# A change to a kernel

A Trainium2 kernel in Tile for eight cores. Each change is traced through the code before it is run; then its result is given, and at the end why.

## The inputs

From the reference program:

~~~python
kernel_name = 'mk_sandwich_d2_jaxref_r8_561d0c'
~~~

The reference program's inputs, by name, type and shape, before any split over the cores:

~~~text
L0_attn_x: bfloat16 [16, 512, 128]
L0_attn_q_w: bfloat16 [128, 128]
L0_attn_k_w: bfloat16 [128, 128]
L0_attn_v_w: bfloat16 [128, 128]
L0_attn_out_w: bfloat16 [128, 128]
L0_attn_out_b: bfloat16 [128]
L0_ffn_w1_w: bfloat16 [512, 128]
L0_ffn_w1_s: bfloat16 [512]
L0_ffn_w2_w: bfloat16 [512, 128]
L0_ffn_w2_s: bfloat16 [512]
L0_ffn_h1_w: bfloat16 [512, 512]
L0_ffn_h1_s: bfloat16 [512]
L0_ffn_h2_w: bfloat16 [512, 512]
L0_ffn_h2_s: bfloat16 [512]
L0_ffn_w3_w: bfloat16 [128, 512]
L0_ffn_w3_s: bfloat16 [128]
L1_attn_w_qkv: bfloat16 [128, 384]
L1_attn_w_out: bfloat16 [128, 128]
L1_ffn_gate_w: bfloat16 [8, 128]
L1_ffn_shared_gate: bfloat16 [256, 128]
L1_ffn_shared_up: bfloat16 [256, 128]
L1_ffn_shared_down: bfloat16 [128, 256]
L1_ffn_r_gate: bfloat16 [8, 256, 128]
L1_ffn_r_up: bfloat16 [8, 256, 128]
L1_ffn_r_down: bfloat16 [8, 128, 256]
~~~

## The kernel

This version passes the check below. Parts that the changes do not touch are left out, as marked.

~~~python
import numpy as np
from concourse import mybir
f16 = mybir.dt.float16
f32 = mybir.dt.float32
bf16 = mybir.dt.bfloat16
AF = mybir.ActivationFunctionType
ALU = mybir.AluOpType
AX = mybir.AxisListType
EPS = 1e-5
SCALE = 1.0 / np.sqrt(8.0)
def input_shard_spec():
    return {"L0_attn_x": (("core_a", "core_b", "hbm"), None, None)}
# ... lines 13 to 34 left out
                V2[j, a] = -im; V2[j, b] = im
                Q2[j, a] = -im; Q2[j, b] = im
                T1[j, a] = 2 / 16 * cos(r)
                T1[j, b] = -2 / 16 * sin(r)
                T2[j, a] = -2 / 16 * sin(r)
                T2[j, b] = 2 / 16 * cos(r)
    return K1, K2, V1, V2, Q1, Q2, T1, T2
def kernel(tc, ins, outs):
    nc = tc.nc
    out = outs[0]
    K1, K2, V1, V2, Q1, Q2, T1, T2 = _dft_consts()
    ident_np = np.eye(128)
    triu = np.triu(np.ones((128, 128)))
    blob = np.concatenate(
        [ident_np, np.eye(128) - 1.0 / 128, triu, np.ones((128, 384)), K1, K2, V1, V2, Q1, Q2, T1, T2], axis=1
    ).astype(np.float16)
    cblob = nc.inline_tensor(blob, name="cblob")
    p = np.arange(128)
    small = np.zeros((128, 16), np.float32)
    for a in range(2):
        small[:, a] = ((p % 32) // 8 == a)
        small[:, 2 + a] = ((p % 32) == 16 + a)
    small[:, 4] = -0.5
    small[:, 8:16] = np.arange(8)[None, :]
    sblob = nc.inline_tensor(small, name="sblob")
    from contextlib import ExitStack
    with ExitStack() as es:
        _body(tc, nc, ins, out, cblob, sblob, es)
LAT = 90.0
TBL = 1290.0
# ... lines 65 to 72 stand in the diff
        self.t = None
        self.left = 0
        self.slot = None
    def __getitem__(self, i):
        return self.t[i]
class Op:
    __slots__ = ("i", "alts", "fn", "deps", "users", "lts", "lat", "tbl", "lock", "chunk", "cp", "ready", "nd", "end", "bias", "stage", "islock", "cols", "cw")
class Rec:
    def __init__(self):
        self.ops = []
        self.lastw = {}
        self.readers = {}
        self.avail = {}
        self.stage = "proj"
    def op(self, eng, cost, fn, r=(), w=(), lat=0.0, tbl=None, lock=None, chunk=0, bias=0.0, cols=0, cw=1.0):
        o = Op()
        o.i = len(self.ops)
        o.alts = eng if isinstance(eng, list) else [(eng, cost)]
        o.fn, o.lat, o.tbl, o.lock, o.chunk, o.bias = fn, lat, tbl, lock, chunk, bias
        o.users = []
        o.ready = 0.0
        o.islock = bias > 0.0
        o.cols, o.cw = cols, cw
        o.stage = self.stage
        deps = set()
        for k in r:
            if k in self.lastw:
                deps.add(self.lastw[k])
            o.ready = max(o.ready, self.avail.get(k, 0.0))
        for k in w:
            if k in self.lastw:
                deps.add(self.lastw[k])
            deps.update(self.readers.get(k, ()))
        for k in r:
            self.readers.setdefault(k, []).append(o)
        for k in w:
            self.lastw[k] = o
            self.readers[k] = []
        deps.discard(o)
        o.deps = deps
        o.nd = len(deps)
        for d in deps:
            d.users.append(o)
        lts = []
        for k in list(r) + list(w):
            lt = k if isinstance(k, LT) else (k[0] if isinstance(k, tuple) and isinstance(k[0], LT) else None)
            if lt is not None and lt.bufs is not None and lt not in lts:
                lts.append(lt)
        o.lts = lts
        for lt in lts:
            lt.left += 1
        self.ops.append(o)
        return o
ENGS = ("PE", "ACT", "DVE", "POOL", "SP")
def priorities(rec):
    for o in reversed(rec.ops):
        c = min(c for _, c in o.alts) + o.lat + o.cols * COLR
        o.cp = c + max((u.cp + LAT for u in o.users), default=0.0)
    return [o.cp - ALPHA * o.chunk + o.bias + BIAS.get(o.stage, 0.0) for o in rec.ops]
def schedule(rec, prio, pick, stats=None):
# ... lines 133 to 141 left out
    order = []
    tbl, lock = "exp", None
    kindlive = {k: 0 for k in CAPS}
# ... lines 145 to 148 left out
    def group(lt):
        g = "ps" if lt.kind in ("S", "T", "M") else (lt.kind or lt.name)
        if g not in slots:
            slots[g] = [0.0] * (PSTOT if g == "ps" else CAPS[lt.kind] if lt.kind else lt.bufs)
        return slots[g]
    def can_alloc(o):
        need, kneed = {}, {}
        for lt in o.lts:
# ... lines 157 to 161 left out
            if lt.kind in ("S", "T", "M"):
                if lock is not None and not o.islock:
                    free -= 2
                kneed[lt.kind] = kneed.get(lt.kind, 0) + 1
                if kindlive[lt.kind] + kneed[lt.kind] > CAPS[lt.kind]:
# ... lines 167 to 173 left out
    while n < len(ops):
# ... lines 175 to 178 left out
        if idle:
            for o in pend:
                if ready[o.i] > now:
                    continue
                es = [(e, c) for e, c in alts[o.i] if e in idle]
                if not es:
                    continue
                e, c = min(es, key=lambda t: t[1])
                if e == "ACT" and lock is not None and (o.tbl == "exp" or (o.tbl == "gelu" and o.lock[0] != lock)):
# ... lines 188 to 192 left out
        if started is not None:
            o = started
            for lt in o.lts:
                if lt not in alive:
# ... lines 197 to 199 left out
                    lt.slot = min(range(len(sl)), key=lambda z: sl[z])
                    sl[lt.slot] = INF
                    relat[lt] = 0.0
                    if lt.kind in ("S", "T", "M"):
                        kindlive[lt.kind] += 1
# ... lines 205 to 209 left out
            if e == "PE":
                tick = int((now + T0) // TICK)
                full = min(1.0, max(0.0, (ham.get(tick - 1, 0.0) - 2700.0) / 800.0))
                c = o.cols * (COLR + full * (COLF - COLR)) + c
                x = now + T0
                rate = o.cols / c if c else 0.0
                while x < now + T0 + c - 1e-6:
                    tk = int((x + 1e-6) // TICK)
                    y = min(now + T0 + c, (tk + 1) * TICK)
                    ham[tk] = ham.get(tk, 0.0) + (y - x) * rate * o.cw
# ... lines 220 to 225 left out
            order.append((o, e))
            if stats is not None:
                stats.setdefault("tl", []).append((now, fin, e, o))
            for lt in o.lts:
                nleft[lt] -= 1
                relat[lt] = max(relat[lt], done + LAT)
                if nleft[lt] == 0:
                    group(lt)[lt.slot] = relat[lt]
                    if lt.kind in ("S", "T", "M"):
                        heapq.heappush(releases, (relat[lt], lt.kind))
            pend.remove(o)
            for u in o.users:
                nd[u.i] -= 1
                same = u.alts[0][0] == e and len(u.alts) == 1
                ready[u.i] = max(ready[u.i], done + (50.0 if same and e != "PE" else 0.0 if same else LAT))
                if nd[u.i] == 0:
                    pend.append(u)
            pend.sort(key=key)
            n += 1
            continue
        cand = [t for t in tfree.values() if t > now]
        cand += [ready[o.i] for o in pend if ready[o.i] > now]
        cand += [f for sl in slots.values() for f in sl if now < f < INF]
        if not cand:
            raise RuntimeError("schedule is stuck: %d of %d" % (n, len(ops)))
        now = min(cand)
    if stats is not None:
        stats.update(end=end, busy=busy)
    return order
def record(K, chunks):
    R = Rec()
    op = R.op
    for name, (t,) in AVAIL.items():
        R.avail[K[name]] = t
    R.avail[(K["xb"], 0)] = 3000.0
    R.avail[(K["xb"], 1)] = 5200.0
    xb, x, xo, sm, ident = K["xb"], K["x"], K["xo"], K["sm"], K["idt"]
    chunk_of = {t: q for q, ts in enumerate(chunks) for t in ts}
    last_q = len(chunks) - 1
    def ident_ap():
        return K["idt"][:, 0:128]
# ... lines 267 to 272 stand in the diff
        junk = LT([128, 128], bf16, "junk", bufs=2)
        def fn(nc, e):
            if e is nc.scalar:
                for i, s_ in enumerate(srcs):
                    bias = {} if zero_mean else dict(bias=K["mub"][:, tiles[i]:tiles[i] + 1])
                    nc.scalar.activation(junk[:], s_(), AF.Square, scale=RS128 if zero_mean else -RS128, accum_out=mv[:, i, 1:2], **bias)
                return
            for st, s_ in zip(sts, srcs):
                nc.vector.bn_stats(out=st[:], in_=s_())
            for i, st in enumerate(sts):
                nc.vector.bn_aggr(out=mv[:, i, :], in_=st[:])
        n = len(srcs)
        alts = [("DVE", 402 if n == 1 else 280 * n + 60)]
        if zero_mean and q in ACTST:
            alts.append(("ACT", 270 * n))
        if tiles is not None and q in ACTPRE:
            alts.append(("ACT", 400 * n))
        op(alts, 0, fn, r=list(keys) + ([K["mub"]] if tiles is not None else []), w=[(mv, i) for i in range(n)] + sts + [junk], chunk=q)
    def rstd_op(q, mv, n, t0=0):
        ve = LT([128, 4], f32, "ve", bufs=8)
        rs = LT([128, 4], f32, "rs", bufs=12)
        def fn(nc, e):
            nc.gpsimd.tensor_tensor(out=ve[:, 0:n], in0=mv[:, t0:t0 + n, 1], in1=K["epsT"][:].to_broadcast([128, n]), op=ALU.add)
            nc.gpsimd.tensor_tensor(out=rs[:, 0:n], in0=ve[:, 0:n], in1=sm[:, 4:5].to_broadcast([128, n]), op=ALU.pow)
        op("POOL", 595 + 160 * n, fn, r=[(mv, t0 + i) for i in range(n)] + [sm], w=[rs, ve], chunk=q)
        return rs
    def pre_ln_T(q, tiles, dst, dkeys, src, skey, fast, evac="ACT"):
        n = len(tiles)
        first = src is xb
        if first:
# ... lines 303 to 320 left out
        for i, t in enumerate(tiles):
            xn = LT([128, 128], f16, "xn", bufs=10)
# ... lines 323 to 326 left out
        pt = psm("M", (128, 4, 128), f16)
# ... lines 328 to 330 left out
        op("PE", 0, fnT, r=xns + [ident], w=[pt], chunk=q, cols=128 * n)
# ... lines 332 to 348 left out
    xnT, Qp, Kp, Va = K["xnT"], K["Qp"], K["Kp"], K["Va"]
    def l0_proj(b):
# ... lines 351 to 359 left out
        for s in range(2):
            for wn, kind in (("WkP", "k"), ("WqP", "q")):
# ... lines 362 to 364 left out
                op("PE", 0, fn, r=[K[wn], xnT[b]], w=[ps], chunk=q, cols=512)
                if kind == "q":
# ... lines 367 to 378 left out
        op("PE", 30, fn, r=[xnT[b], K["vT"]], w=[pv], chunk=q, cols=512)
        def fn(nc, e):
            nc.scalar.copy(out=Va[b][:, :, :, 0:8], in_=pv[:].rearrange("p (n h d) -> p n h d", n=4, d=8))
        op("ACT", 500, fn, r=[pv], w=[Va[b]], chunk=q)
# ... lines 383 to 386 left out
    def smt(j, e_):
        rk, ws, parts = [], [], []
        q = 0
        if e_ is not None:
# ... lines 391 to 395 left out
            hs_e = heads(k)
            s, a = k // 4, (k // 2) % 2
            pTs = [psm("T", (128, 4, 128)) for _ in hs_e]
            Qa = d["Qa"]
            def fnT(nc, hs_=hs_e, pTs=pTs, Qa=Qa, b=b):
                for kt in range(4):
                    for z, (h, s, a, i) in enumerate(hs_):
                        r = slice(32 * i, 32 * i + 32)
                        nc.tensor.matmul(pTs[z][:, kt, :], lhsT=Kp[b][s][a][r, 128 * kt:128 * kt + 128], rhs=Qa[r, s, :], start=True, stop=True)
            rk += [Qa, Kp[b][s][a]]
            ws += pTs
            parts.append(fnT)
        if j is not None:
            t, k = divmod(j, 8)
            b, tl = t // 4, t % 4
            if e_ is None:
                q = chunk_of[t]
                R.stage = ("max", t)
            if k == 0:
                ast[t] = dict(bm=LT([128, 16, 8], f32, "bm", bufs=3))
            hs_j = heads(k)
            s, a = k // 4, (k // 2) % 2
            pss = [psm("S") for _ in range(2)]
            def fnS(nc, hs_=hs_j, pss=pss, b=b, tl=tl):
                for (h, s, a, i), pS in zip(hs_, pss):
                    r = slice(32 * i, 32 * i + 32)
                    nc.tensor.matmul(pS[:], lhsT=Qp[b][s][r, tl * 128:(tl + 1) * 128], rhs=Kp[b][s][a][r, :], start=True, stop=True)
            rk += [Qp[b][s], Kp[b][s][a]]
            ws += pss
            parts.insert(0, fnS)
# ... lines 426 to 432 stand in the diff
            qj = chunk_of[j // 8]
            for z, ((h, s, a, i), pS) in enumerate(zip(hs_j, pss)):
                def fn(nc, e, h=h, pS=pS, bm=bm):
                    nc.vector.tensor_reduce(out=bm[:, h, :], in_=pS[:].rearrange("p (k c) -> p k c", c=64), axis=AX.X, op=ALU.max)
                op("DVE", 602, fn, r=[pS], w=[(bm, h)], chunk=qj)
            if j % 8 == 7:
                max_fin(j // 8)
        if e_ is not None:
            t, k = divmod(e_, 8)
            q = chunk_of[t]
            R.stage = ("exp", t)
            pO = ast[t]["pO"]
            Ps = []
            for z in range(2):
                P = LT([128, 4, 128], f16, "P", bufs=8)
                def fn(nc, e, P=P, z=z, pTs=pTs):
                    nc.scalar.activation(P[:], pTs[z][:], AF.Exp, scale=float(SCALE))
                op("ACT", 480, fn, r=[pTs[z]], w=[P], chunk=q, tbl="exp")
                Ps.append(P)
            for z in range(2):
                h = hs_e[z][0]
# ... lines 454 to 460 stand in the diff
        q = chunk_of[t]
        b, tl = t // 4, t % 4
        bm = ast[t]["bm"]
        mp = LT([128, 16], f32, "mp", bufs=2)
        m = LT([128, 16], f32, "m", bufs=2)
        df = LT([128, 16], f32, "df", bufs=3)
        mg = K["mneg"][t % 2]
        def fn(nc, e):
            nc.vector.tensor_reduce(out=mp[:], in_=bm[:, :, 0:7], axis=AX.X, op=ALU.max)
            nc.vector.tensor_tensor(out=m[:], in0=mp[:], in1=bm[:, :, 7], op=ALU.max)
            nc.vector.tensor_scalar(out=mg[:, :, :, 16:18], in0=m[:].rearrange("p (s i a) -> p s i a", s=2, i=4), scalar1=-1.0, scalar2=None, op0=ALU.mult)
            nc.vector.tensor_tensor(out=df[:], in0=mp[:], in1=m[:], op=ALU.subtract)
        op("DVE", 690, fn, r=[(bm, h) for h in range(16)], w=[mp, m, df, mg], chunk=q)
        Qa = LT([128, 2, 128], f16, "Qa", bufs=3)
        pq = psm("M", (128, 2, 128))
        def fn(nc, e):
            for s in range(2):
                nc.tensor.matmul(pq[:, s, :], lhsT=K["WqP"][:, s, :, :].rearrange("p i c -> p (i c)"), rhs=xnT[b][:, tl * 128:(tl + 1) * 128], start=True, stop=False)
                nc.tensor.matmul(pq[:, s, :], lhsT=mg[:, s, :, :].rearrange("p i c -> p (i c)"), rhs=ident_ap(), start=False, stop=True)
        op("PE", 0, fn, r=[mg, xnT[b], K["WqP"]], w=[pq], chunk=q, cols=512)
        def fn(nc, e):
            nc.scalar.copy(out=Qa[:], in_=pq[:])
        op("ACT", 270, fn, r=[pq], w=[Qa], chunk=q)
        ef = LT([128, 16], f32, "ef", bufs=3)
        def fn(nc, e):
            nc.scalar.activation(ef[:], df[:], AF.Exp, scale=float(SCALE))
        op("ACT", 110, fn, r=[df], w=[ef], chunk=q, tbl="exp")
        pO = LT([128, 16, 9], f32, "pO", bufs=1, kind="V")
        ast[t].update(Qa=Qa, ef=ef, pO=pO)
    def attn_fin(t):
        q = chunk_of[t]
        ef, pO = ast[t]["ef"], ast[t]["pO"]
# ... lines 493 to 495 left out
        o = LT([128, 16, 8], f16, "o", bufs=2)
        def fn(nc, e):
            nc.vector.scalar_tensor_tensor(out=l[:], in0=ef[:], scalar=1.0, in1=pO[:, :, 8], op0=ALU.add, op1=ALU.mult)
            nc.vector.reciprocal(out=rl[:], in_=l[:])
            nc.vector.tensor_tensor(out=o[:], in0=pO[:, :, 0:8], in1=rl[:].unsqueeze(2).to_broadcast([128, 16, 8]), op=ALU.mult)
        op("DVE", 710, fn, r=[ef] + [(pO, h) for h in range(16)], w=[l, rl, o], chunk=q)
        pt = psm("M", (128, 128), f16)
        def fn(nc, e):
            nc.tensor.transpose(pt[:], o[:].rearrange("p h d -> p (h d)"), ident_ap())
        op("PE", 0, fn, r=[o], w=[pt], chunk=q, cols=128)
        oTs = LT([128, 128], f16, "oTs", bufs=2)
# ... lines 507 to 509 left out
        py = psm("M", (128, 1, 128))
# ... lines 511 to 513 left out
        op("PE", 0, fn, r=[oTs, K["oT"], K["obm"], K["cb"]], w=[(py, 0)], chunk=q, cols=256)
# ... lines 515 to 518 left out
    def prep():
# ... lines 520 to 534 left out
        def mm_copy(pcost, acost, mms, dst, rk, shape=(128, 512), dt=f32):
            ps = psm("M", shape, dt)
            def fn(nc, e):
                mms(nc, ps)
            op("PE", 0, fn, r=rk, w=[ps], cols=pcost / 0.86)
# ... lines 540 to 570 left out
        mm_copy(110, 110, lambda nc, p: nc.tensor.transpose(p[:], K["gwh"][:], K["idt"][0:8, 0:8]), lambda p: [(K["gT"][:], p[:])], [K["gwh"]], (128, 8), f16)
# ... lines 572 to 583 left out
    def ffn(q, tiles, fast):
        n = len(tiles)
        W = n * 128
        xT = LT([128, W], f16, "fxT%d" % n, bufs=3)
        pre_ln_T(q, tiles, lambda: xT[:].rearrange("p (n c) -> p n c", n=n), [xT], x, lambda t: (x, t), fast)
        h = LT([128, 4, W], f16, "fh%d" % n, bufs=5)
        for c in range(4):
            pab = psm("M", (128, 2, W))
# ... lines 592 to 594 left out
            op("PE", 0, fn, r=[xT, K["w1T"], K["w2T"]], w=[pab], chunk=q, cols=2 * W)
            glu(q, W, pab, lambda h_=h, c=c: h_[:, c, :], (h, c), lambda c=c: K["s1h"][:, c:c + 1], lambda c=c: K["s12"][:, c:c + 1], fast, [K["s1h"], K["s12"]])
        for li, wn in enumerate(("h1T", "h2T")):
            h2 = LT([128, 4, W], f16, "fh%d" % n, bufs=5)
            pps = []
            for c2 in range(2):
                pp = psm("M", (128, 2, W))
# ... lines 602 to 606 left out
                op("PE", 0, fn, r=[(h, k) for k in range(4)] + [K[wn]], w=[pp], chunk=q, bias=GB if li else 0.0, cols=8 * W)
# ... lines 608 to 620 left out
        py = psm("M", (128, n, 128))
        for i, t in enumerate(tiles):
# ... lines 623 to 625 left out
            op("PE", 0, fn, r=[(h, k) for k in range(4)] + [K["w3sT"]], w=[(py, i)], chunk=q, cols=512)
        post_ln(q, tiles, py)
    def glu(q, W, P, dst, dkey, s_th, s_mul, fast, rk=()):
# ... lines 629 to 631 left out
        op("ACT", 55 + (90 if rk else 0) + 0.834 * W, fn, r=[P] + list(rk), w=[th], chunk=q)
        if fast:
            g = LT([128, W], f32, "fg%d" % W, bufs=4)
        else:
            bs = LT([128, W], f16, "bs%d" % W, bufs=4)
            g = LT([128, W], f16, "fgh%d" % W, bufs=4)
            def fn(nc, e):
                nc.scalar.mul(bs[:], P[:, 1, :], s_mul())
            op("ACT", 55 + (90 if rk else 0) + 0.834 * W, fn, r=[P] + list(rk), w=[bs], chunk=q)
# ... lines 641 to 643 left out
        if fast:
            def fn(nc, e):
                nc.vector.scalar_tensor_tensor(out=dst(), in0=P[:, 1, :], scalar=s_mul(), in1=g[:], op0=ALU.mult, op1=ALU.mult)
            op("DVE", 130 + 1.042 * W, fn, r=[P, g] + list(rk), w=[dkey], chunk=q)
# ... lines 648 to 653 left out
    def l1(q, tiles, fast):
# ... lines 655 to 657 left out
        xT = LT([128, W], f16, "fxT%d" % n, bufs=3)
        pre_ln_T(q, tiles, lambda: xT[:].rearrange("p (n c) -> p n c", n=n), [xT], x, lambda t: (x, t), fast)
        for i, t in enumerate(tiles):
# ... lines 661 to 663 left out
            op("PE", 0, fn, r=[xT, K["Wkv"]], w=[pk], chunk=q, cols=512)
# ... lines 665 to 668 left out
            kv = LT([128, 256], f16, "kv", bufs=4)
# ... lines 670 to 673 left out
        pc = psm("M", (128, W))
# ... lines 675 to 680 left out
        op("PE", 0, fn, r=[kvs[t] for t in tiles] + [K["cb"]], w=[pc], chunk=q, cols=sum(2 * (W - (t - tiles[0]) * 128) for t in tiles))
# ... lines 682 to 684 left out
        def fn(nc, e):
            if prev is None:
# ... lines 687 to 689 left out
        op("ACT", (60 if prev is None else 155) + 0.834 * W, fn, r=[pc] + ([prev[0]] if prev else []), w=[Cs], chunk=q)
        P12 = LT([128, 2, W], f16, "P12%d" % n, bufs=2)
        pq = psm("M", (128, 2, W))
# ... lines 693 to 695 left out
        op("PE", 0, fn, r=[xT, K["Wq12"]], w=[pq], chunk=q, cols=2 * W)
# ... lines 697 to 699 left out
        py = psm("M", (128, n, 128))
        for i, t in enumerate(tiles):
# ... lines 702 to 704 left out
            op("PE", 0, fn, r=[P12, K["M12"]], w=[(py, i)], chunk=q, cols=256)
        post_ln(q, tiles, py)
    def moe(q, tiles, fast):
        n = len(tiles)
        W = n * 128
        xT = LT([128, W], f16, "mxT%d" % n, bufs=2)
        pre_ln_T(q, tiles, lambda: xT[:].rearrange("p (n c) -> p n c", n=n), [xT], x, lambda t: (x, t), fast)
        pl = psm("M", (128, n, 8))
# ... lines 713 to 715 left out
        op("PE", 50, fn, r=[xT, K["gT"]], w=[pl], chunk=q)
# ... lines 717 to 721 left out
        oh16 = LT([128, n, 16], f16, "oh16%d" % n, bufs=2)
# ... lines 723 to 742 left out
        pw = psm("M", (16, n, 128), f16)
# ... lines 744 to 746 left out
        op("PE", 0, fn, r=[oh16], w=[pw], chunk=q, cols=128 * n)
        wTs = LT([16, n, 128], f16, "wTs%d" % n, bufs=2)
# ... lines 749 to 751 left out
        bc = LT([128, 2, 8, W], f16, "bc%d" % n, bufs=2)
# ... lines 753 to 760 left out
        hT = LT([128, 4, W], f16, "mh%d" % n, bufs=2)
        half_ = lambda: 0.5
        for half in range(2):
            P = psm("M", (128, 2, W))
            def fn(nc, e, half=half, P=P):
                for j, wn in enumerate(("sgT", "suT")):
                    nc.tensor.matmul(P[:, j, :], lhsT=K[wn][:, 0, half * 128:(half + 1) * 128], rhs=xT[:], start=True, stop=True)
            op("PE", 0, fn, r=[xT, K["sgT"], K["suT"]], w=[P], chunk=q, bias=-3000.0, cols=2 * W)
            glu(q, W, P, lambda half=half: hT[:, half, :], (hT, half), half_, half_, fast)
        xe = LT([128, 8, W], f16, "xe%d" % n, bufs=2)
# ... lines 771 to 775 left out
        he = LT([128, 2, 8, W], f16, "he%d" % n, bufs=2)
        for half in range(2):
            P = psm("M", (128, 2, W))
            for j, wn in enumerate(("rgT", "ruT")):
                for g4 in range(2):
                    def fn(nc, e, half=half, P=P, j=j, wn=wn, g4=g4):
                        for e_ in range(4 * g4, 4 * g4 + 4):
                            nc.tensor.matmul(P[:, j, :], lhsT=K[wn][:, 0, e_ * 256 + half * 128:e_ * 256 + half * 128 + 128], rhs=xe[:, e_, :], start=(e_ == 0), stop=(e_ == 7))
                    op("PE", 0, fn, r=[(xe, g4), K[wn]], w=[P], chunk=q, cols=4 * W)
            glu(q, W, P, lambda half=half: hT[:, 2 + half, :], (hT, 2 + half), half_, half_, fast)
            for e0 in range(0, 8, 4 if fast else 2):
# ... lines 787 to 790 left out
                def fn(nc, e, half=half, e0=e0, ne=ne):
                    e.tensor_tensor(out=he[:, half, e0:e0 + ne, :], in0=hT[:, 2 + half, :].unsqueeze(1).to_broadcast([128, ne, W]), in1=bc[:, 0, e0:e0 + ne, :], op=ALU.mult)
                op(alts, 0, fn, r=[(hT, 2 + half), (bc, 0)], w=[(he, half, e) for e in range(e0, e0 + ne)], chunk=q)
        py = psm("M", (128, n, 128))
        for i, t in enumerate(tiles):
            def fn(nc, e, i=i):
                ts_ = slice(i * 128, (i + 1) * 128)
                for half in range(2):
                    nc.tensor.matmul(py[:, i, :], lhsT=hT[:, half, ts_], rhs=K["sdT"][:, half, :], start=(half == 0), stop=False)
                for half in range(2):
                    for e_ in range(8):
                        nc.tensor.matmul(py[:, i, :], lhsT=he[:, half, e_, ts_], rhs=K["rdT"][:, half, e_, :], start=False, stop=(half == 1 and e_ == 7))
            op("PE", 0, fn, r=[(hT, 0), (hT, 1), K["sdT"]] + [(he, hf, e_) for hf in range(2) for e_ in range(8)] + [(K["rdT"], c, qq) for c in range(2) for qq in range(2)], w=[(py, i)], chunk=q, cols=18 * 128)
        post_ln(q, tiles, py, dst=xo)
    def send(q, tiles):
        n = len(tiles)
        lo = tiles[0]
        def fn(nc, e):
            cc = K["cc"]()
            cc.remote_dma_broadcast_einops(K["ev"][q][:], xo[:, lo:lo + n, :].rearrange("p t d -> p (t d)"), remote_sem=cc.sems[q], repeat="R p f -> S p R f")
            cc.wait_inc(cc.sems[q], 16, acquire=[K["ev"][q][:]])
        op("POOL", 400, fn, r=[(xo, t) for t in tiles], w=[("arrived", q)], lat=4500, chunk=q)
        for z in range(2):
            def fn(nc, e, z=z):
                for i in range(n):
                    nc.sync.dma_start(out=K["o_v"][:, 4 * z:4 * z + 4, lo + i, :], in_=K["ev"][q][:, 4 * z:4 * z + 4, i * 128:(i + 1) * 128])
            op("SP", 400 * n, fn, r=[("arrived", q)], w=[("stored", q, z)], lat=3500, chunk=q)
    l0_proj(0)
    R.stage = "prep"
    prep()
    R.stage = "proj1"
    l0_proj(1)
    for j in range(64 + LAG):
        smt(j if j < 64 else None, j - LAG if j >= LAG else None)
    for q, tiles in enumerate(chunks):
        fast = q in FAST
        R.stage = ("ffn", q)
        ffn(q, tiles, fast)
        R.stage = ("l1", q)
        l1(q, tiles, fast)
        R.stage = ("moe", q)
        moe(q, tiles, fast)
        R.stage = ("send", q)
        send(q, tiles)
    return R
# ... lines 836 to 842 stand in the diff
ACTST = {0, 1, 2, 3}
ACTPRE = {0, 1, 2, 3}
RS128 = float(1.0 / np.sqrt(128.0))
LN_ANY = [("POOL", 770), ("DVE", 230)]
LNA = [LN_ANY, LN_ANY, LN_ANY, LN_ANY]
AVAIL = {
    "kT": (4100.0,), "qT": (5600.0,), "vT": (6500.0,), "idt": (3800.0,), "sm": (4800.0,), "cb": (6500.0,),
    "w1T": (9500.0,), "w2T": (10500.0,), "h1T": (12700.0,), "h2T": (14800.0,),
    "qkvT": (16000.0,), "sgT": (17200.0,), "suT": (18400.0,), "rgT": (20500.0,), "ruT": (22600.0,), "wo": (24500.0,),
    "gw": (24700.0,), "sdn": (25000.0,), "rdn": (26500.0,),
}
def const_tiles(mk):
    K = {}
    for name, shape, dt in [
        ("xb", [128, 8, 128], bf16), ("cb", [128, 1536], f16), ("idt", [128, 256], f16), ("sm", [128, 16], f32),
        ("kT", [128, 1, 128], bf16), ("qT", [128, 1, 128], bf16), ("vT", [128, 1, 128], bf16), ("ow", [128, 128], bf16),
        ("w3n", [128, 512], bf16), ("sc", [128, 18], bf16), ("w1T", [128, 1, 512], bf16), ("w2T", [128, 1, 512], bf16),
        ("h1T", [128, 4, 512], bf16), ("h2T", [128, 4, 512], bf16), ("qkvT", [128, 3, 128], bf16), ("sgT", [128, 1, 256], bf16),
        ("suT", [128, 1, 256], bf16), ("rgT", [128, 1, 2048], bf16), ("ruT", [128, 1, 2048], bf16), ("wo", [128, 128], bf16),
        ("gw", [8, 128], bf16), ("sdn", [128, 256], bf16), ("rdn", [128, 8, 256], bf16),
        ("x", [128, 8, 128], f32), ("xo", [128, 8, 128], bf16), ("WqP", [128, 2, 4, 32], f16), ("WkP", [128, 2, 4, 32], f16),
        ("epsT", [128, 1], f32), ("mu", [128, 8, 2], f32), ("mub", [128, 8], f32), ("s1h", [128, 4], f32), ("s12", [128, 4], f32), ("scf", [128, 18], f32), ("obm", [128, 128], f16),
        ("cms", [128, 128], f16), ("oT", [128, 128], f16), ("w3sT", [128, 4, 128], f16), ("sdT", [128, 2, 128], f16),
        ("rdT", [128, 2, 8, 128], f16), ("Wkv", [128, 512], f16), ("Wq12", [128, 256], f16), ("M12", [128, 2, 128], f16),
        ("woc", [128, 128], f16), ("gT", [128, 8], f16), ("gwh", [8, 128], f16),
    ]:
        K[name] = mk(shape, dt, name)
    K["mneg"] = [mk([128, 2, 4, 32], f16, f"mneg{i}") for i in range(2)]
    K["xnT"] = [mk([128, 512], f16, f"xnT{b}") for b in range(2)]
    K["Qp"] = [[mk([128, 512], f16, f"Qp{b}{s}") for s in range(2)] for b in range(2)]
    K["Kp"] = [[[mk([128, 512], f16, f"Kp{b}{s}{a}") for a in range(2)] for s in range(2)] for b in range(2)]
    K["Va"] = [mk([128, 4, 16, 9], f16, f"Va{b}") for b in range(2)]
    return K
def _body(tc, nc, ins, out, cblob, sblob, es):
    cst = es.enter_context(tc.sbuf_pool(name="cst", bufs=1))
# ... lines 878 to 883 stand in the diff
        lt.t = cst.tile(shape, dt, name=name)
        return lt
    K = const_tiles(mk)
    K["wdr"] = [nc.dram_tensor(f"scr{i}", [16, 128 * len(ts)], f16) for i, ts in enumerate(CHUNKS)]
    K["ev"] = [cst.tile([128, 8, 128 * len(ts)], bf16, name=f"ev{q}") for q, ts in enumerate(CHUNKS)]
    K["o_v"] = out[:, :, :].flatten_outer_dims().rearrange("(r t p) d -> p r t d", r=8, p=128)
    K["ccs"] = []
    def get_cc():
        if not K["ccs"]:
            c = tc.collective(replica_groups=[list(range(8))], shared_outs=[e_[:] for e_ in K["ev"]], sems=len(CHUNKS))
            K["cch"] = c.__enter__()
            K["ccs"].append(c)
        return K["cch"]
    K["cc"] = get_cc
    x_in = ins["L0_attn_x"][:, :, :].flatten_outer_dims().rearrange("(t p) d -> p t d", p=128)
    def wT(name, key, view=None):
        nc.sync.dma_start_transpose(out=K[name][:], in_=view if view is not None else ins[key][:, :])
    nc.sync.dma_start(out=K["xb"][:, 0:4, :], in_=x_in[:, 0:4, :])
    nc.scalar.dma_start(out=K["idt"][:], in_=cblob[:, 0:256])
    nc.scalar.dma_start(out=K["sm"][:], in_=sblob[:, :])
    wT("kT", "L0_attn_k_w")
    wT("qT", "L0_attn_q_w")
    wT("vT", "L0_attn_v_w")
    nc.scalar.dma_start(out=K["xb"][:, 4:8, :], in_=x_in[:, 4:8, :])
    nc.scalar.dma_start(out=K["cb"][:], in_=cblob[:, 256:])
    K["ins"] = ins
    wT("w1T", "L0_ffn_w1_w")
    wT("w2T", "L0_ffn_w2_w")
    wT("h1T", "L0_ffn_h1_w")
    wT("h2T", "L0_ffn_h2_w")
    wT("qkvT", "L1_attn_w_qkv")
    wT("sgT", "L1_ffn_shared_gate")
    wT("suT", "L1_ffn_shared_up")
    wT("rgT", None, ins["L1_ffn_r_gate"][:, :, :].flatten_outer_dims())
    wT("ruT", None, ins["L1_ffn_r_up"][:, :, :].flatten_outer_dims())
    nc.sync.dma_start(out=K["wo"][:], in_=ins["L1_attn_w_out"][:, :])
    nc.sync.dma_start(out=K["gw"][:], in_=ins["L1_ffn_gate_w"][:, :])
    nc.sync.dma_start(out=K["sdn"][:], in_=ins["L1_ffn_shared_down"][:, :])
    nc.sync.dma_start(out=K["rdn"][:], in_=ins["L1_ffn_r_down"][:, :, :].rearrange("e d f -> d e f"))
    nc.gpsimd.memset(K["epsT"][:], EPS)
    warm = cst.tile([128, 1], f32, name="warm")
    nc.scalar.activation(warm[:], K["epsT"][:], AF.Exp)
    nc.vector.memset(K["WqP"][:], 0.0)
    nc.vector.memset(K["WkP"][:], 0.0)
    for m in K["mneg"]:
        nc.vector.memset(m[:], 0.0)
    for v in K["Va"]:
        nc.vector.memset(v[:], 0.0)
        nc.vector.memset(v[64:128, 3, :, 8:9], 1.0)
    R = record(K, CHUNKS)
    prio = priorities(R)
    pick = [0] * len(R.ops)
    if PLAN is not None:
        prio, pick = PLAN
    order = schedule(R, prio, pick)
    engs = {"PE": nc.tensor, "ACT": nc.scalar, "DVE": nc.vector, "POOL": nc.gpsimd, "SP": nc.sync}
    for o, e in order:
        for lt in o.lts:
# ... lines 942 to 947 stand in the diff
                    lt.t = wk.tile(lt.shape, lt.dt, name=f"{lt.name}_{lt.slot}", bufs=1)
        o.fn(nc, engs[e])
    for c in K["ccs"]:
        c.__exit__(None, None, None)
~~~

## The check

Each version is built for the chip and then run in the instruction-level simulator with its race detector on. The run must end, and the outputs must be finite and agree with the reference within bounds. A version can fail by a data race, a semaphore race, a deadlock, NaN or inf, wrong values, a read of memory that it has not written, or a refusal by the build. The simulator fills memory that was never written with NaN and refuses most reads of bytes that still belong to an earlier tile. Tile gives a tile its slot at its first write; tiles of one tag take their slots in the order in which the code first writes them, while other ready work may be reordered; a deadlock over slots is found when the kernel is built. The race detector takes semaphore waits and drains, with what follows from them, as order. Queue order serves between TensorE's matmuls and transposes, except in the row-tile case below; on another engine it does not order a compute instruction's write after an earlier compute instruction's read, whatever the distance. It also counts as data races, when nothing orders them, two engines on one PSUM bank and 32-partition quadrant, reads included; two matmuls from different row tiles of one tiling mode into one bank and quadrant; and two Pool instructions in which different Q7 cores both read or both write the same 16 partitions, the cores being counted from each operand's start partition. A wait on an engine's compute instruction covers its earlier compute instructions. Most reads of SBUF or PSUM bytes last written under another tensor's name are refused, padding included.

## Change 1, to the kernel above

~~~diff
--- before.py
+++ after.py
@@ -65,8 +65,8 @@
 T0 = 8500.0
 TICK = 8192 / 2.4
 COLR, COLF = 0.8334, 0.5
-CAPS = {'S': 4, 'T': 4, 'M': 6, 'V': 1}
-PSTOT = 7
+CAPS = {'S': 6, 'T': 6, 'M': 4, 'V': 1, 'H': 3}
+PSTOT = 6
 class LT:
     def __init__(self, shape, dt, name, bufs=None, kind=None):
         self.shape, self.dt, self.name, self.bufs, self.kind = shape, dt, name, bufs, kind
@@ -267,6 +267,11 @@
     def Cm_ap():
         return K["idt"][:, 128:256]
     def psm(kind="M", shape=(128, 512), dt=f32):
+        size = 2 if dt is f16 else 4
+        for z in shape[1:]:
+            size *= z
+        if kind == "M" and size <= 1024:
+            kind = "H"
         return LT(list(shape), dt, "ps", bufs=PSTOT, kind=kind)
     def stats_op(q, srcs, keys, mv, zero_mean=False, tiles=None):
         sts = [LT([128, 6], f32, "bnst", bufs=16) for _ in srcs]
@@ -426,7 +431,7 @@
         def fn(nc, e):
             for f in parts:
                 f(nc)
-        op("PE", 190 if len(parts) == 2 else 100, fn, r=rk, w=ws + [("order", "ST")], chunk=q, cols=512, cw=0.5 * len(parts))
+        op("PE", 220 if len(parts) == 2 else 100, fn, r=rk, w=ws + [("order", "ST")], chunk=q, cols=512, cw=0.5 * len(parts))
         if j is not None:
             R.stage = ("max", j // 8)
             bm = ast[j // 8]["bm"]
@@ -454,7 +459,7 @@
                 def fn(nc, e, z=z, h=h, Ps=Ps, pO=pO, b=t // 4):
                     for kt in range(4):
                         nc.tensor.matmul(pO[:, h, :], lhsT=Ps[z][:, kt, :], rhs=Va[b][:, kt, h, :], start=(kt == 0), stop=(kt == 3))
-                op("PE", 60, fn, r=[Ps[z], Va[t // 4]], w=[(pO, h)], chunk=q, cols=36)
+                op("PE", 75, fn, r=[Ps[z], Va[t // 4]], w=[(pO, h)], chunk=q, cols=36)
             if k == 7:
                 attn_fin(t)
     def max_fin(t):
@@ -836,7 +841,100 @@
 GB = 889.0
 LAG = 11
 BIAS = {('l1', 2): -29023.0, ('max', 1): 32702.0, ('exp', 3): 37181.0, ('max', 0): 67976.0, ('fin', 4): -4704.0, ('exp', 5): 85969.0, ('exp', 0): 71260.0, ('exp', 1): -20920.0, ('exp', 2): -15655.0, ('exp', 4): 83428.0, ('exp', 6): 61193.0, ('exp', 7): 35353.0, ('send', 0): -34872.0, ('fin', 5): 18902.0, ('send', 2): -93952.0, ('max', 4): 4239.0, ('fin', 1): 83015.0, ('send', 3): -2547.0, ('moe', 0): -24883.0, ('moe', 1): -150822.0, ('moe', 2): 23085.0, ('moe', 3): 99111.0, ('l1', 0): -46163.0, ('l1', 1): -37941.0, ('l1', 3): 11695.0, ('fin', 0): 25664.0, ('fin', 2): -6783.0, ('fin', 3): -58003.0, ('fin', 6): 94220.0, ('fin', 7): 55827.0, ('max', 2): -41778.0, ('max', 3): -77218.0, ('max', 5): 6041.0, ('max', 6): -12466.0, ('max', 7): 39778.0, ('ffn', 0): -123056.0, ('ffn', 1): -46495.0, ('ffn', 2): -26868.0, ('ffn', 3): 12316.0, 'proj1': 1119.0, 'prep': -10555.0, ('send', 1): -60325.0, 'proj': 63551.0}
-PLAN = None
+PLAN = (
+[
+    369756, -26943, 111619, -205012, 222161, -73809, -395144, 183879, 298143, 356092, -471827, 89754, -270704, 186381, 87450, 351894, 523138, 482893,
+    -100657, -249010, 926827, 438925, -499415, -119579, -56490, 38164, -17628, -133537, -488997, -79970, 645026, 59555, 173975, 444224, -128440,
+    -490575, 385524, 196796, 356055, 811274, 93970, 458472, 246642, -148706, 72690, -15898, -528052, -17826, 39214, 433729, -531556, 32495, 447026,
+    -621436, -75557, 687572, 296541, 155971, 578366, 246327, -329195, -407670, -26839, -515188, 171692, -193478, -183891, -531889, -101382, -2597,
+    527151, -174561, 82677, -260454, 48615, 301948, -423645, -275929, 90534, -72475, 165118, -157628, 680544, -35702, 174330, 222763, -30957, 503336,
+    332003, 44029, 1146683, 215335, -502874, 645765, 344464, 305353, 741815, 336200, 403986, 201579, 125352, 636056, -335098, 161883, 872391, 454067,
+    -80183, 79593, -16367, 642893, -16128, 361888, 14004, -164480, 295055, 7128, -47304, 283381, -489426, -743340, -10990, 919670, -45021, 764488,
+    6560, -367794, 515449, -241106, 125168, -499735, -1555, 76659, 16535, 602603, -59472, 508250, -201497, -407783, 7806, 425727, -410234, 197621,
+    -610009, -753450, -650305, -207669, 454254, -122640, -47062, -542208, -150712, -95291, -173349, 5554, 85303, -140795, 194208, 175816, -285551,
+    -517129, 264009, -666890, 567941, -9765, 299281, -271634, 42080, -175053, 564360, 185647, 121574, 143657, -159713, -309155, -54093, -557880,
+    -94181, 140872, -193478, 263429, -423491, -273336, 466520, 786406, 426845, 54689, -17379, -185255, 69259, 354296, 77540, 158369, 181052, -56409,
+    114328, -311643, -163753, 377303, 491092, 331309, -66514, 178616, -348387, -537039, -441223, 30597, 176421, -246207, -102620, -177653, 192514,
+    85916, -582801, -6143, -210079, 117480, 10064, 573926, 375494, 43862, 1063873, 933462, 364280, 735959, 302591, 893995, -93286, 263913, 123339,
+    218080, 370170, 185264, -564044, -379842, -319269, 647005, 398409, 6322, -520727, -140314, 9387, 141781, 220185, -721256, 388943, 3303, -63099,
+    249592, 63880, 373588, -161016, 276544, 495941, 322956, -222869, -372840, -244296, 531189, 125408, -47189, -203947, 963120, -190991, 739251,
+    -7638, 186292, 289602, -194403, -136890, 349139, 419524, 277102, 100702, -278453, 60203, 157375, 1063599, 298821, 202771, 173172, 393556, 556857,
+    690658, -145909, 687841, 289213, -228279, -273147, 83762, 249663, 374422, 641077, 736329, 473848, 193585, 478667, 191757, 392120, -385421,
+    -174389, 119448, 256014, 435707, -19679, 365229, 161744, 443105, -11522, 17470, 306440, 662272, -312899, 437626, -189920, 21335, 11359, 51465,
+    8484, -526442, 153090, -89241, -157359, 181800, 241075, 42408, 633650, 610523, 122219, 664939, 718786, 1208018, 321892, -42215, 772608, 269580,
+    -52469, 228885, 151289, 382607, -243414, 111966, -81340, 275173, -213561, 731323, 1185203, -69111, 47962, 291622, -186135, 535353, -14074,
+    -319761, -280351, 89302, 452974, 322104, -526321, -208179, 42448, -518556, 414990, 440293, 508647, 797995, 216523, 117526, -10986, 102011,
+    439147, -328718, -149728, -387899, 151926, -446732, 606814, -106964, 123542, 143959, -373010, 28907, 316917, -98261, 123926, 192763, -366367,
+    -144402, -91605, 285640, -108142, 295642, 30036, 58445, 136063, 24069, 266926, -391423, 184904, 287876, 420083, 336298, -140059, -6067, -128390,
+    286961, 209980, -305017, -571552, 314113, 526846, -745630, -66869, 189102, -653374, 551983, 172504, -137713, -448739, -698823, -120410, -569922,
+    -41467, -139187, -50568, 233097, -666678, -110356, 472370, -469118, 642735, 102941, -296304, 156022, -193872, -310211, -87257, -80842, 327458,
+    424598, -45072, -37345, 97826, -323127, 330367, -54437, 264069, 112427, 401747, 224636, 88756, -307052, 377546, -98842, 516844, -136883, 290788,
+    508683, 552166, 326355, 238183, 365236, 370816, 494104, 412824, -57324, 196616, 434334, 82990, 233426, 81449, 278633, -31839, -202193, 144285,
+    392517, -222253, 479501, 151329, -521795, 77814, -504895, 94285, 167035, 83642, -426855, -145821, 607725, 350804, -535478, -425320, -222389,
+    83224, 400908, -26164, 286943, -290042, 96312, 537640, 136703, 296378, 144324, 390764, -169193, 87652, 2362, 229558, 952022, -56962, -147339,
+    -96019, 93815, 78224, 633731, -73551, -496019, -6769, 289568, 233060, 91193, 315296, -52231, 277648, 183458, 121394, 117533, 793687, 471961,
+    592268, -593048, 378663, -284997, -46454, 338081, -128703, 386128, 841808, 467770, 438459, -472084, -204512, -534879, -65109, 229169, 170684,
+    544002, -42211, 131641, 356717, -19990, 21113, -100987, -113527, 294388, -154883, 762320, 37324, 69069, 204340, 310508, -54425, 375003, -93483,
+    188373, 572762, 103643, -172100, -32821, -20329, -136107, -191404, -244339, 55162, -820763, 259391, -55142, 401108, 94085, -166352, -129116,
+    -106671, 531893, -59616, -554504, 109503, 1903, -286483, 77018, -240343, -548888, 346409, -34974, 104412, -459228, 324377, -267965, -430430,
+    92844, 68810, -172499, -3171, 318142, 277484, 56371, -153072, 227233, -159575, 157405, 44064, 17364, 471582, -430179, 24781, 143076, 181968,
+    597794, 287922, 684982, 108636, -1619, 44643, 67020, 168390, 248974, -584635, 300789, 280296, 158276, -48400, 716058, 73582, 398536, -115102,
+    -234508, 80651, 385511, -224078, -245470, -481070, 721613, 119008, 62436, -145580, -523543, -6758, -100455, 330257, -36628, -119118, -2967,
+    397186, 640271, 260256, -194519, -520882, -407703, 894752, -609253, 81714, -571345, -196197, 21804, -8463, -233064, -23512, -319370, -347156,
+    -525390, 51295, -340268, -87650, -418120, -490328, 513855, 135600, 525405, -62356, -369237, 1116339, 795105, 193622, -260631, 160303, 36289,
+    645334, 197466, -109561, 205472, -107069, -427472, -387776, 347308, -549305, 288740, 746474, -117277, 67689, -537875, 97881, 443577, 115764,
+    -264230, -364171, -521771, 62013, -192465, -74081, 249523, 210910, -519379, 148669, 48083, -177573, -417320, -128361, -486916, 287951, -13719,
+    -426531, 310285, -83912, -178242, -386486, -483494, 235943, -17768, -130177, -140287, 141265, 599145, -587756, -377066, 46370, -305984, -273603,
+    53252, -453986, 97402, 65962, 352315, -157308, -534834, -216118, -160269, 111218, 170296, -757060, 273439, -91315, 143176, -34587, -534893,
+    -446008, -289610, 247765, -286551, 360925, 183518, 64486, 419787, 56000, 630135, -249388, -105703, -197170, -39503, 95928, 86485, -249164,
+    -108971, -281041, -197976, 231324, 342260, -270952, 187463, 433156, 281031, -40983, -86277, 508092, 477290, -281754, 109257, 73395, -150476,
+    -470163, -139645, -95828, -169168, 290625, 434659, 434077, 20850, 81952, 68297, 300774, -287209, -284388, 348912, 246013, -182959, 343925,
+    263801, 287340, 45979, -117931, -12598, 261316, 504055, 26949, 46982, 26416, 248667, -100471, -139168, 140921, -137196, -421793, -73233, -643176,
+    -161135, 352073, -762516, -517685, 144377, 343438, 376570, -49708, -50607, 435213, 23206, -45298, 465526, 47488, 201947, -96556, 890921, -24153,
+    -96408, -338116, -618210, -432445, 42272, 40057, -45313, -265204, 403956, -270172, 112827, -91037, 274555, 369551, -126739, -14262, 284995,
+    209459, 1106303, 195624, -271400, 220658, -20966, 473365, -50977, -39291, -69051, -127420, 192911, 287655, 49348, 157998, 175696, -232077,
+    110012, 384161, 230375, 109536, -227920, -215568, -15912, 57678, 272800, -40110, -188696, 266409, -500797, -211277, -399809, -394509, -377797,
+    20362, -41587, -123844, -19780, 377950, 82439, -245478, 281577, -510393, 227353, 130032, 109514, -215718, -101612, -402434, 227752, 386084,
+    165501, -521655, 200410, -381328, 144192, 9923, 295897, 262998, -123987, 19247, -7309, 141001, -318633, 85635, 128085, -262560, 7939, -6323,
+    221555, 146116, 271297, 598570, -55020, 206596, 240236, 71724, 160648, 832569, 344510, -752215, 84948, 63698, 116518, 164035, 1177292, 524358,
+    -277845, 96997, -93572, -65053, -254796, -184803, -316, 410955, 39417, -257291, -63570, -213136, 140864, 22230, -427507, -196177, 654261, 201262,
+    393779, 681908, -424045, -267672, 173163, 69032, -17784, -133626, 59133, 75749, 318019, -218445, 118466, -386106, -291673, 441109, 756874, 43513,
+    164073, -382729, 267902, -18422, -62279, -13504, 230475, 636984, 676213, -213115, 302168, 90915, -656156, -288328, -265528, 131631, -305726,
+    44661, -547368, 221741, -12434, -110763, 718189, -35560, -408556, -241324, -6042, -124824, -62181, -246452, -142322, -212039, 470172, -413425,
+    -76507, -230693, 825854, -61130, -373051, 434775, 97602, -391483, -141060, -485779, 170655, 16130, 253935, 1050932, 604254, 703693, 67647,
+    1200774, 48789, 956234, 858028, 471212, 656838, 580671, 765687, 806270, 87411, 369400, -67754, 40130, 229539, 320085, -203107, -98484, 204034,
+    146517, 144662, -160421, 280866, 414669, 222976, -339110, 96349, -231931, 369375, 71424, 84866, 537259, 233330, -223373, -153337, 153844, 203976,
+    -390084, -37325, 541773, 1055379, -214965, 277277, -678822, -30465, 257783, 222428, 56220, -64124, -118081, -425728, 301601, 519352, 233693,
+    243969, 40374, -1364, -536035, 312403, 267669, -247202, 144029, 24843, 425390, 104211, -460327, -38151, -33823, 343137, 163957, 363393, 357785,
+    -866699, 592046, 144087, -408254, -216600, 316220, 175882, 45459, 630827,
+],
+[
+    0, 0, 0, 0, 2, 2, 0, 0, 0, 0, 0, 0, 0, 0, 0, 0, 0, 0, 0, 0, 0, 0, 0, 0, 0, 0, 0, 0, 0, 0, 0, 0, 0, 0, 0, 0, 0, 0, 0, 0, 0, 0, 0, 0, 0, 0, 0, 0,
+    0, 0, 0, 0, 0, 0, 0, 0, 0, 2, 1, 2, 0, 0, 0, 0, 0, 0, 0, 0, 0, 0, 0, 0, 0, 0, 0, 0, 0, 0, 0, 0, 0, 0, 0, 0, 0, 0, 0, 0, 0, 0, 0, 0, 0, 0, 0, 0,
+    0, 0, 0, 0, 0, 0, 0, 0, 0, 0, 0, 0, 0, 0, 0, 0, 0, 0, 0, 0, 0, 0, 0, 0, 0, 0, 0, 0, 0, 0, 0, 0, 0, 0, 0, 0, 0, 0, 0, 0, 0, 0, 0, 0, 0, 0, 0, 0,
+    0, 0, 0, 0, 0, 0, 0, 0, 0, 0, 0, 0, 0, 0, 0, 0, 0, 0, 0, 0, 0, 0, 0, 0, 0, 0, 0, 0, 0, 0, 0, 2, 0, 0, 0, 0, 0, 0, 0, 0, 0, 0, 0, 0, 0, 0, 0, 0,
+    0, 0, 0, 0, 0, 0, 0, 0, 0, 0, 0, 0, 0, 0, 0, 0, 0, 0, 0, 0, 0, 0, 0, 0, 0, 0, 0, 0, 0, 0, 0, 0, 0, 0, 0, 0, 0, 0, 0, 0, 0, 0, 0, 0, 0, 0, 0, 0,
+    0, 0, 0, 0, 0, 0, 0, 0, 0, 0, 0, 0, 0, 0, 0, 0, 0, 0, 0, 0, 0, 0, 0, 0, 0, 0, 0, 0, 0, 0, 0, 0, 0, 0, 0, 0, 0, 0, 0, 0, 0, 0, 0, 0, 0, 0, 0, 0,
+    0, 0, 0, 0, 0, 0, 0, 0, 0, 0, 0, 0, 0, 0, 0, 0, 0, 0, 0, 0, 0, 2, 0, 0, 0, 0, 0, 0, 0, 0, 0, 0, 0, 0, 0, 0, 0, 0, 0, 0, 0, 0, 0, 0, 0, 0, 0, 0,
+    0, 0, 0, 0, 0, 0, 0, 0, 0, 0, 0, 0, 0, 0, 0, 0, 0, 0, 0, 0, 0, 0, 0, 0, 0, 0, 0, 0, 0, 0, 0, 0, 0, 0, 0, 0, 0, 0, 0, 0, 0, 0, 0, 0, 0, 0, 0, 0,
+    0, 0, 0, 0, 0, 0, 0, 0, 0, 0, 0, 0, 0, 0, 0, 0, 0, 0, 0, 0, 0, 0, 0, 0, 0, 0, 0, 0, 0, 0, 0, 0, 0, 0, 0, 0, 0, 0, 0, 0, 0, 0, 0, 0, 0, 0, 0, 0,
+    0, 0, 0, 0, 0, 0, 0, 0, 0, 0, 0, 1, 0, 0, 0, 0, 0, 0, 0, 0, 0, 0, 0, 0, 0, 0, 0, 0, 0, 0, 0, 0, 0, 0, 0, 0, 0, 0, 0, 0, 0, 0, 0, 0, 0, 0, 0, 0,
+    0, 0, 0, 0, 0, 0, 0, 0, 0, 0, 0, 0, 0, 0, 0, 0, 0, 0, 0, 0, 0, 0, 0, 0, 0, 0, 0, 0, 0, 0, 0, 0, 0, 0, 0, 0, 0, 0, 0, 0, 0, 0, 0, 0, 0, 0, 0, 0,
+    0, 0, 0, 0, 0, 0, 0, 0, 0, 0, 0, 0, 0, 0, 0, 0, 0, 0, 0, 0, 0, 0, 0, 0, 0, 0, 0, 0, 0, 0, 0, 0, 0, 0, 0, 0, 0, 0, 0, 0, 0, 0, 0, 0, 0, 0, 0, 0,
+    0, 0, 0, 0, 0, 0, 0, 0, 0, 0, 0, 0, 0, 0, 0, 0, 0, 0, 0, 0, 0, 0, 0, 0, 0, 0, 0, 0, 0, 0, 0, 0, 0, 0, 0, 0, 0, 0, 0, 0, 0, 0, 1, 0, 0, 0, 0, 0,
+    0, 0, 0, 0, 0, 0, 0, 1, 0, 0, 0, 0, 1, 0, 0, 0, 0, 2, 0, 0, 0, 0, 0, 0, 0, 0, 0, 0, 0, 0, 0, 0, 2, 0, 0, 0, 2, 0, 1, 2, 0, 0, 0, 0, 0, 0, 0, 0,
+    0, 0, 0, 0, 0, 0, 0, 0, 0, 0, 1, 0, 2, 2, 0, 0, 0, 0, 0, 0, 0, 0, 0, 0, 0, 0, 0, 0, 0, 0, 0, 0, 0, 0, 0, 1, 0, 0, 0, 0, 0, 0, 0, 0, 0, 2, 2, 0,
+    2, 2, 0, 0, 0, 0, 0, 0, 0, 1, 0, 1, 2, 0, 0, 0, 1, 0, 0, 0, 0, 0, 0, 1, 0, 2, 0, 0, 0, 0, 0, 0, 0, 0, 0, 0, 0, 0, 2, 0, 0, 0, 0, 2, 0, 0, 0, 0,
+    2, 0, 0, 0, 0, 0, 0, 0, 0, 0, 1, 0, 0, 0, 0, 0, 1, 1, 0, 0, 0, 0, 0, 0, 0, 0, 0, 0, 0, 0, 0, 0, 1, 0, 0, 0, 1, 0, 0, 1, 0, 0, 0, 0, 0, 0, 0, 0,
+    0, 0, 0, 0, 0, 0, 0, 0, 2, 0, 0, 0, 0, 1, 0, 0, 0, 0, 0, 0, 0, 0, 0, 2, 0, 1, 2, 2, 0, 0, 0, 0, 0, 0, 0, 0, 1, 0, 1, 0, 0, 0, 2, 0, 0, 0, 0, 0,
+    0, 1, 0, 0, 1, 0, 0, 0, 0, 0, 0, 0, 0, 0, 0, 0, 2, 0, 0, 0, 0, 2, 0, 0, 0, 0, 2, 0, 0, 0, 0, 0, 0, 0, 0, 0, 0, 0, 0, 0, 2, 0, 2, 1, 0, 0, 0, 0,
+    0, 0, 0, 0, 0, 0, 0, 0, 0, 0, 2, 0, 0, 0, 1, 0, 2, 2, 0, 0, 0, 0, 0, 0, 0, 0, 0, 0, 0, 0, 0, 0, 0, 0, 1, 0, 0, 0, 0, 1, 0, 0, 0, 0, 0, 0, 0, 0,
+    0, 0, 1, 2, 0, 0, 0, 0, 0, 0, 0, 0, 0, 2, 1, 0, 1, 0, 0, 0, 0, 0, 0, 0, 0, 0, 0, 2, 0, 0, 0, 0, 0, 0, 0, 0, 0, 0, 0, 0, 0, 0, 0, 0, 0, 0, 0, 2,
+    0, 0, 0, 0, 0, 0, 0, 0, 0, 0, 0, 0, 0, 0, 1, 0, 0, 0, 0, 0, 2, 1, 0, 0, 0, 0, 0, 0, 0, 0, 0, 0, 0, 0, 0, 0, 2, 0, 0, 0, 0, 0, 1, 2, 0, 0, 0, 0,
+    0, 0, 0, 0, 0, 0, 0, 0, 0, 0, 0, 0, 1, 0, 0, 0, 0, 1, 0, 0, 0, 0, 0, 0, 0, 0, 0, 0, 2, 0, 0, 1, 0, 0, 0, 0, 0, 0, 0, 0, 0, 1, 0, 1, 0, 0, 0, 0,
+    0, 0, 0, 0, 0,
+],
+)
 ALPHA = 4598.0
 CHUNKS = [[0, 1], [2, 3], [4, 5], [6, 7]]
 FAST = set()
@@ -878,6 +976,7 @@
     wk = es.enter_context(tc.sbuf_pool(name="wk", bufs=2))
     psB = [es.enter_context(tc.psum_pool(name=f"psB{i}", bufs=1)) for i in range(PSTOT)]
     psV = es.enter_context(tc.psum_pool(name="psV", bufs=1))
+    psH = es.enter_context(tc.psum_pool(name="psH", bufs=1)) if CAPS["H"] > 1 else None
     es.enter_context(tc.manual_schedule())
     def mk(shape, dt, name):
         lt = LT(shape, dt, name)
@@ -942,6 +1041,8 @@
             if lt.t is None:
                 if lt.kind == "V":
                     lt.t = psV.tile(lt.shape, lt.dt, name="pO")
+                elif lt.kind == "H":
+                    lt.t = (psH if lt.slot else psV).tile(lt.shape, lt.dt, name=f"h{lt.slot}")
                 elif lt.kind:
                     lt.t = psB[lt.slot].tile(lt.shape, lt.dt, name="ps")
                 else:
~~~

### Trace

1. The hunks in the diff's order:
 - `CAPS`/`PSTOT`: S and T caps go 4 to 6, M goes 6 to 4, a new kind H has 3 slots, and full-bank pools go 7 to 6.
 - `psm`: an M tile of at most 1024 bytes per partition becomes kind "H".
 - `smt`: modelled PE cost 190 to 220, and 60 to 75 for the pO matmuls.
 - `PLAN`: None becomes a priority list and a pick list.
 - `_body`: a new pool `psH`.
 - Emission: H tiles come from `psV` (slot 0) or `psH` (slots 1, 2), named `h{slot}`.

2. Which tiles become H? The size is element size times the product of `shape[1:]`. With two tiles per chunk:
 - `pq` in `max_fin`, (128, 2, 128) f32: 4*2*128 = 1024, H.
 - `py`, (128, 2, 128) f32: 1024, H. In `attn_fin`, (128, 1, 128): 512, H.
 - `pt`, (128, 4, 128) f16 in `pre_ln_T`: 1024, H.
 - `pw`, (16, 2, 128) f16: 512, H.
 - `pab`, `pp` and P, (128, 2, 256) f32: 2048, still M.
 - `pc`, (128, 256) f32: 1024, H.
 - S tiles at 2048 bytes and T tiles pass their kinds explicitly and stay.

 The shape handed to LT is unchanged, so every AP on these tiles keeps its meaning.

3. Does the list scheduler know kind H? `kindlive = {k: 0 for k in CAPS}` gains a key. In `group`, `g = "ps" if lt.kind in ("S", "T", "M") else (lt.kind or lt.name)` gives "H", and the slot list is `CAPS[lt.kind]`, three zeros. On start, `lt.slot = min(range(len(sl)), ...)` yields 0, 1 or 2, then INF until the last user. V takes the same path with one slot. H is outside the kindlive and `releases` branches, consistently at allocation and release. No KeyError follows from the printed lines.

4. Can H starve the scheduler? The first H tile in the record is a `pre_ln_T` `pt`, freed after its evacuation. A middle case is `max_fin`: `pq` takes a slot, and the ACT copy to Qa frees it. The last chunk's `py` is held until `post_ln` finishes. Each is held by a short PE-then-evacuate chain, though `post_ln` is left out. S and T pairs need two slots each from six, and `free -= 2` still leaves four. Lines 157–161 and 167–173 are left out, so absence of the "schedule is stuck" error cannot be shown completely; no printed cycle produces it.

5. Does PLAN fit the record? The pick list has 23 rows of 48 plus 5, which is 1109 entries. The operation count rests on omitted helpers and cannot be formed. Picks of 2 need entries with several alternatives; `stats_op` can have two (DVE, ACT), while other alternatives are partly unseen. Priorities alone do not violate data order, since `nd` must reach zero before an op enters `pend`. The cost hunks likewise alter only modelled time.

6. Does a matmul group in one H tile break a group open beside it? If h0 lay in pO's bank, a `start=True` there would clear has_written over the bank and the quadrants written. The PSUM page of the Trainium skill warns that this makes an open group overwrite its partial sum. Each pO op, however, runs `kt` 0..3 inside one `fn`, `pq` runs its two matmuls per s in one `fn`, and each `py[:, i, :]` closes inside its own `fn`. PE groups are not interleaved, so completed data would survive because only bits are cleared. This suspicion closes at `start=(kt == 0), stop=(kt == 3)`.

7. Now space in PSUM. Six `psB` pools hold one name each, "ps", `bufs=1`: six banks. `psV` formerly held one name, "pO": one bank. The old total was 7 + 1 = 8, the whole 16 KiB partition. After the change `psV` also serves `name=f"h{lt.slot}"` with slot 0, and `psH` serves "h1" and "h2".

 Do these names share a slot? In `wk`, `f"{lt.name}_{lt.slot}"` with `bufs=1` separates live tiles by name, so distinct names are distinct tags. pO and h0 are therefore two allocations in `psV`; h1 and h2 are two in `psH`.

8. What does each cost? The evident intent is byte packing: pO is 16*9*4 = 576, and 576 + 1024 = 1600 fits 2048; h1 + h2 = 2048 fits one bank. But a PSUM tile is padded to one bank, and two live tiles never share one. Counted that way, `psV` needs 2 banks, `psH` needs 2 and `psB` needs 6: 10 banks, or 20480 bytes, against 16384. The PSUM page of the Trainium skill gives eight 2 KiB banks per partition. The overrun is 4096 bytes.

 Are all four names created? pO is created once per attention tile. The h names depend on the slots chosen: `min` takes the lowest equally free slot, so slot 0 comes first, and untouched slots hold 0.0 and beat a released slot whose time is later. The first three H allocations thus use h0, h1 and h2. All names exist, and the pools stay open through `es`.

9. If the allocator instead packed the pool by bytes, what follows? ACT could read h1 (say the Qa copy) while PE writes h2 in the same bank and quadrants. The dependency sets in `Rec.op` are per tile, and bank serialization within a tensor does not obviously cover two tiles. That would be a bank race unless the builder tracks the shared bank. This branch is met only if step 8's padding does not apply.

10. New operands: f16 transposes write f16 H tiles as they wrote M tiles, and evacuations stay on ACT or DVE where printed. `K["ev"]`, the collective, the semaphores and the DMA queues are untouched. Nothing printed reads a new name before a write, because each H tile is first written by its PE op.

11. Weighing: the space overrun is met first, while the kernel is built, and does not depend on the schedule. The bank race is second and conditional on byte packing. The residual hope is that packing inside a pool is allowed and shared banks are serialized; the exact 6 + 1 + 1 count shows the design relies on it. The forecast is a refusal for lack of PSUM space, with real doubt left by the allocator's unprinted detail.

Verdict before the run: the build refuses it (chance of passing: 39 in 100).

### Result

The version was refused by the build.

~~~text
ValueError: Not enough space for pool "psH" with 4 kb per partition, max_allocated=0 in MemoryType.PSUM. There was 0 banks left
Pool allocated at kernel.py:1118
~~~

## Trying a fix

Step 8 found it: h1 and h2 pad to two banks, the message's 4 kb for "psH", while psB's six and psV's two (pO, h0) leave 0. Halves must be views of one tile per bank; f16 tiles, differing in dtype, stay M.

~~~diff
--- before.py
+++ after.py
@@ -271,5 +271,5 @@
         for z in shape[1:]:
             size *= z
-        if kind == "M" and size <= 1024:
+        if kind == "M" and dt is f32 and size <= 1024:
             kind = "H"
         return LT(list(shape), dt, "ps", bufs=PSTOT, kind=kind)
@@ -977,6 +977,15 @@
     psB = [es.enter_context(tc.psum_pool(name=f"psB{i}", bufs=1)) for i in range(PSTOT)]
     psV = es.enter_context(tc.psum_pool(name="psV", bufs=1))
-    psH = es.enter_context(tc.psum_pool(name="psH", bufs=1)) if CAPS["H"] > 1 else None
+    psH = es.enter_context(tc.psum_pool(name="psH", bufs=1))
     es.enter_context(tc.manual_schedule())
+    halves = [psV.tile([128, 512], f32, name="hb0"), psH.tile([128, 512], f32, name="hb1")]
+    def half_view(bank, off, shape):
+        w = 1
+        for z in shape[1:]:
+            w *= z
+        v = halves[bank][0:shape[0], off:off + w]
+        if len(shape) == 3:
+            v = v.rearrange("p (a b) -> p a b", a=shape[1])
+        return v
     def mk(shape, dt, name):
         lt = LT(shape, dt, name)
@@ -1041,7 +1050,7 @@
             if lt.t is None:
                 if lt.kind == "V":
-                    lt.t = psV.tile(lt.shape, lt.dt, name="pO")
+                    lt.t = half_view(0, 0, lt.shape)
                 elif lt.kind == "H":
-                    lt.t = (psH if lt.slot else psV).tile(lt.shape, lt.dt, name=f"h{lt.slot}")
+                    lt.t = half_view((lt.slot + 1) // 2, 256 * ((lt.slot + 1) % 2), lt.shape)
                 elif lt.kind:
                     lt.t = psB[lt.slot].tile(lt.shape, lt.dt, name="ps")
~~~

Six psB banks plus one tile each in psV and psH make eight. pO takes 144 of 256 columns and each H view at most 256. Both halves belong to one tensor, so Tile serializes engines on its bank, and each printed group there closes inside one op. The risks are indexing of views, an unseen tile of higher rank, and f16 tiles adding load to M's four slots, which could leave the list scheduler stuck. These look smaller than the overrun. Chance of passing: 77 in 100.

The patched version passed the check.

The run confirms that eight banks suffice, that the views index and schedule, and that sharing a bank passes the race check; it was not run on a chip. The patch cures the fault. It gives up half-bank slots for small f16 tiles: "stay M" is true of the kernel before the change, but the failing version made them H. Unlike separate banks, shared halves order engines on their bank. The `psm` hunk was not tested alone.

## Why change 1 failed

Each separately named PSUM tile is padded to a whole bank, however few its bytes; the language rules give the padding, and the PSUM page of the Trainium skill gives eight banks of 2 KiB per partition. Before the change each pool held one name, so 7 `psB` banks and 1 `psV` bank made 8 and padding added no bank. The second names in `psV` and `psH` ended that.

On a chip. The build refuses this version, so no program exists and nothing reaches a chip.

The trace in hindsight. Step 8 decided it, on step 7's reading that distinct names are distinct allocations. Both hold. Step 6's "PE groups are not interleaved" is too wide: in `moe` the routed `P` group opens in the op of `g4` 0 and stops in the op of `g4` 1, so other PE work may run between them. `P` at 2048 bytes is a full-bank M tile, so no H tile or pO shares its bank and step 6's conclusion stands. The result settles step 11's residual hope: names inside a pool are not packed by bytes. Step 9's race was conditional on such packing and does not arise in the failing version. The patched version does share banks, but through slices of one tile, and it passed the race check. Step 6's case, h0 beside pO in one bank, becomes real there, and its reasoning that each pO group closes inside one `fn` applies. Some matmul bodies that write H tiles, such as the one for `pc`, are left out, so for their groups only the pass speaks. Steps 4 and 5 rested on left-out lines, but the refusal settles for the failing version that the scheduler did not get stuck: `schedule` must return before the emission loop makes any H tile, and the space asked for counts both `h1` and `h2`. The patched version returns small f16 tiles to kind M, so its schedule may differ; its pass shows that it did not get stuck either.

To carry over. When a change adds small PSUM tiles under new tags in pools (their names, where no `tag=` is given), count at least one whole bank per tag and buffer of the open pools, unless `offset=` places the tiles, however few their bytes, against eight; data that must share a bank at the same time needs one tile and slices of it.
